# A change to a kernel

A Trainium2 kernel in raw Bass. Each change is traced through the code before it is run; then its result is given, and at the end why.

## The inputs

From the reference program:

~~~python
kernel_name = 'mk_early_fusion_d2_tok_img768_r4_f1f5f2'
~~~

The reference program's inputs, by name, type and shape:

~~~text
x: float32 [16, 3, 96, 96]
txt: float32 [16, 512, 192]
L0_tok_ln_w: float32 [3, 96, 96]
L0_tok_ln_b: float32 [3, 96, 96]
L0_tok_conv_w: float32 [3, 3, 1, 1]
L0_tok_conv_b: float32 [3]
L0_tok_proj_w: float32 [192, 768]
L0_tok_proj_b: float32 [192]
L0_tok_pos_emb: float32 [1, 36, 192]
L0_attn_W_qkv: float32 [192, 576]
L0_attn_W_proj: float32 [192, 192]
L0_attn_b_proj: float32 [192]
L0_attn_proj_mat: float32 [44, 16]
L0_ffn_Wqk: float32 [192, 384]
L0_ffn_bqk: float32 [384]
L0_ffn_Wv: float32 [3, 192, 64]
L0_ffn_bv: float32 [3, 64]
L0_ffn_conv_w: float32 [64, 1, 3]
L0_ffn_conv_b: float32 [64]
L0_ffn_glob: float32 [4, 64]
L0_ffn_pos_bias: float32 [64, 64]
L0_ffn_Wg1: float32 [192, 32]
L0_ffn_bg1: float32 [32]
L0_ffn_Wg2: float32 [32, 3]
L0_ffn_bg2: float32 [3]
L0_ffn_Wp: float32 [192, 192]
L0_ffn_bp: float32 [192]
L1_attn_wq: float32 [192, 192]
L1_attn_bq: float32 [192]
L1_attn_wk: float32 [192, 192]
L1_attn_bk: float32 [192]
L1_attn_wv: float32 [192, 192]
L1_attn_bv: float32 [192]
L1_attn_wo: float32 [192, 192]
L1_attn_bo: float32 [192]
L1_attn_th1_w: float32 [12, 12]
L1_attn_th1_b: float32 [12]
L1_attn_th2_w: float32 [12, 12]
L1_attn_th2_b: float32 [12]
L1_ffn_Ws: float32 [192, 9]
L1_ffn_bs: float32 [9]
L1_ffn_W1: float32 [9, 192, 768]
L1_ffn_b1: float32 [9, 768]
L1_ffn_W2: float32 [9, 768, 192]
L1_ffn_b2: float32 [9, 192]
~~~

## The kernel

This version passes the check below. Parts that the changes do not touch are left out, as marked.

~~~python
from contextlib import ExitStack
import concourse.bass as bass
from concourse import mybir
from concourse.alu_op_type import AluOpType as ALU
ACT = mybir.ActivationFunctionType
AX = mybir.AxisListType
F32, I32, U32 = mybir.dt.float32, mybir.dt.int32, mybir.dt.uint32
B = 16
IMG, PATCH, CH = 96, 16, 3
SIDE = IMG // PATCH
NPATCH = SIDE * SIDE
PIX = CH * PATCH * PATCH
NTXT = 512
N = NPATCH + NTXT
R = 110
T = 5
NP = R * T
LAST = N - R * (T - 1)
D = 192
C = 96
KC = D // C
H = 12
HD = D // H
M = 44
HM = H * M // KC
E0 = 3
HD0 = D // E0
HID = 32
# ... lines 29 to 31 left out
SL = 128
SLOT_TILES = (B * N + E1 * (SL - 1)) // SL
NEG = -1.0e30
QT = 10
QG = 9
NG = 5
GQ = QT * QG
NTILE = NP // QT
# ... lines 40 to 44 left out
PC = 64
NC = D // PC
# ... lines 47 to 56 left out
        self.sem, self.per, self.first = nc.alloc_semaphore(name), per, int(primed)
# ... lines 58 to 64 left out
class Count:
    def __init__(self, nc, name, first=0):
        self.sem, self.first = nc.alloc_semaphore(name), first
    def prime(self, eng):
        eng.sem_inc(self.sem, self.first)
    def at(self, base, k):
# ... lines 71 to 84 left out
def chunked(w):
    return w.rearrange("(c p) n -> p c n", c=KC)
def row(v):
    return v.rearrange("(a n) -> a n", a=1)
def setup(k, A):
    nc = k.nc
    k.wide = nc.alloc_sbuf_tensor("X", [128, B * T, D], F32)
    k.X = k.wide[0:R]
    k.ident = nc.alloc_sbuf_tensor("ident", [128, 128], F32)
# ... lines 94 to 96 left out
    k.PS = nc.alloc_psum_tensor("PS", [128, 8, 512], F32)
def early_weights(k, pf_ctx, ga_ctx):
    nc = k.nc
    def sb(ctx, name, shape):
# ... lines 101 to 109 stand in the diff
    ga.cw = sb(ga_ctx, "ga_cw", [HD0, 3])
    ga.cb = sb(ga_ctx, "ga_cb", [HD0, 1])
    pf.wK = sb(pf_ctx, "pf_wK", [128, NC, HM + D])
# ... lines 113 to 118 left out
    pf.mv = sb(pf_ctx, "pf_mv", [R, B * T, 2])
    pf.ve = sb(pf_ctx, "pf_ve", [R, B, T])
    pf.rstd = sb(pf_ctx, "pf_rstd", [R, B, T])
    pf.stat, pf.aggr, pf.var, pf.powed = (nc.alloc_semaphore("pf_" + n) for n in ("stat", "aggr", "var", "powed"))
def late_weights(k, ctx):
    nc = k.nc
    def sb(name, shape):
        return ctx.enter_context(nc.sbuf_tensor("w_" + name, shape, F32))
# ... lines 127 to 130 left out
    th.wv = sb("th_wv", [C + 1, KC, D])
# ... lines 132 to 135 left out
    th.one = sb("th_one", [128, 2])
# ... lines 137 to 155 left out
def patch_tokens(k, A):
    nc, X, PS = k.nc, k.X, k.PS
    KP = PIX // 128
# ... lines 159 to 161 left out
    with ExitStack() as ctx:
        def sb(name, shape):
            return ctx.enter_context(nc.sbuf_tensor("tk_" + name, shape, F32))
        feat = sb("feat", [C, HM])
        wqk = sb("wqk", [C, KC, 2 * D])
# ... lines 167 to 179 left out
        xn = sb("xn", [W3, 2, PIX])
        xT = sb("xT", [128, 2, KP, W3])
        y = sb("y", [W3, NG3, D])
        st = sb("st", [W3, NG3, 2, 6])
        mv = sb("mv", [W3, NG3, 2])
# ... lines 185 to 187 left out
        rstd = sb("rstd", [W3, NG3])
        shift = sb("shift", [W3, NG3])
        def sem(name):
            return nc.alloc_semaphore("tk_" + name)
        proj_in, w_in, ln_in, text_in = sem("proj_in"), sem("w_in"), sem("ln_in"), sem("text_in")
# ... lines 193 to 201 left out
        HC, PAIRS, HV = H // KC, H // 2, HD + 1
        PW = 2 * M + 1
        pieces = A["L0_attn_W_qkv"].rearrange("(c p) n -> p c n", p=PC)
        pf = k.pf
        with nc.Block() as block:
# ... lines 207 to 225 left out
            def _(sp):
# ... lines 227 to 427 left out
class Norm:
# ... lines 429 to 431 left out
        def sb(n, shape):
            return ctx.enter_context(nc.sbuf_tensor(name + n, shape, F32))
        self.st = sb("st", [R, T, 6])
        self.mv = sb("mv", [R, T, 2])
        self.ve = sb("ve", [R, T])
        self.rstd = sb("rstd", [R, T])
        self.xn = sb("xn", [R, T, D])
        self.xT = sb("xT", [C + 1, KC, NP])
# ... lines 440 to 466 left out
    def pe(self, pe, b):
        PS, ident = self.k.PS, self.k.ident
        for t in range(T):
            pe.wait_ge(self.xn_ready.sem, self.xn_ready.now(b, t + 1))
            for c in range(KC):
                bank, at = (c, t * R) if t < T - 1 else (2, c * R)
# ... lines 473 to 476 left out
        PS, W = self.k.PS, (T - 1) * R
# ... lines 478 to 483 left out
def kin(c):
    return C + 1 if c == KC - 1 else C
def performer(k, A):
    nc, X, PS, ident = k.nc, k.X, k.PS, k.ident
    EPS, HC, PAIRS = 1e-4, H // KC, H // 2
    HALF = 0.125 ** 0.5
    NT = B * T
# ... lines 491 to 494 left out
    PW, HV = 2 * M + 1, HD + 1
# ... lines 496 to 498 left out
    with ExitStack() as ctx:
        def sb(name, shape):
            return ctx.enter_context(nc.sbuf_tensor("pf_" + name, shape, F32))
        st, mv, ve, rstd = k.pf.st, k.pf.mv, k.pf.ve, k.pf.rstd
        xn = sb("xn", [R, 4, NC, 2, PC])
        xT = sb("xT", [128, 3, NC, NP])
# ... lines 505 to 524 left out
        fT = sb("fT", [2 * M, 2, PAIRS, R])
        z = sb("z", [128, 2, R])
        oT = sb("oT", [128, 2, 2, R])
        def sem(name):
            return nc.alloc_semaphore("pf_" + name)
        stat, aggr, var, powed = k.pf.stat, k.pf.aggr, k.pf.var, k.pf.powed
        xn_in = sem("xn_in")
        turned, xT_in = (sem(n) for n in ("turned", "xT_in"))
        spilled = [sem(f"spilled{i}") for i in range(3)]
        loaded = [sem(f"loaded{i}") for i in range(3)]
        halved, kvscaled = sem("halved"), sem("kvscaled")
# ... lines 536 to 544 stand in the diff
        oT_in, yprod, xadd = (sem(n) for n in ("oT_in", "yprod", "xadd"))
        STEPS = NT // 2
        KSTEPS = (NT + LAG) // 2 + 3
# ... lines 548 to 553 left out
        def cols(u):
            return slice(u % T * R, u % T * R + R)
        def qslot(u):
            return (B + u // T) % 3
        with nc.Block() as block:
            @block.sync
            def _(sp):
                def load(i):
# ... lines 562 to 567 left out
                    for s in {g % 3, i % 3}:
                        sp.wait_ge(spilled[s], 16 * len(range(s, done, 3)))
                    for a in range(2):
# ... lines 571 to 584 stand in the diff
                    sp.dma_start(ga.wg2[HID:HID + 1, e], row(A["L0_ffn_bg2"])).then_inc(ga_in, 16)
                sp.dma_start(ga.wpa[:], A["L0_ffn_Wp"][0:2 * HD0]).then_inc(ga_in, 16)
                sp.dma_start(ga.wpb[0:HD0], A["L0_ffn_Wp"][2 * HD0:D]).then_inc(ga_in, 16)
                sp.dma_start(ga.wpb[HD0:HD0 + 1], row(A["L0_ffn_bp"])).then_inc(ga_in, 16)
                sp.dma_start(ga.cw[:], A["L0_ffn_conv_w"].rearrange("d a w -> d (a w)")).then_inc(ga_in, 16)
                sp.dma_start(ga.cb[:], A["L0_ffn_conv_b"].rearrange("(d a) -> d a", a=1)).then_inc(ga_in, 16)
                for b in range(B):
# ... lines 592 to 594 left out
                    sp.dma_start(spill[b], xT[0:PC, b % 3].rearrange("p c n -> p (c n)")).then_inc(spilled[b % 3], 16)
                for i in range(1, B):
                    load(i)
                sp.wait_ge(text_in, 16 * (T + 1))
                sp.wait_ge(ga_in, NGA)
            @block.gpsimd
            def _(pool):
# ... lines 602 to 606 left out
                pool.wait_ge(filled, 3)
                pool.memset(oT[REST:REST + 1, :, 1, :], 1.0).then_inc(filled, 1)
                pool.wait_ge(filled, 4)
# ... lines 610 to 618 stand in the diff
                    if b >= 2:
                        pool.wait_ge(topped, b - 1)
                        pool.partition_all_reduce(stab[:, b - 2:b - 1], top[:, b - 2:b - 1], 128, bass.bass_isa.ReduceOp.max) \
# ... lines 622 to 626 left out
                def sums(t, i):
                    return parts(t, i)[:, :, :, HD:HV].broadcast_to([2 * M, PAIRS, 2, HD])
# ... lines 629 to 661 left out
            def _(dve):
# ... lines 663 to 795 left out
            def _(act):
# ... lines 797 to 856 left out
                def features(u):
                    if 0 <= u < NT:
# ... lines 859 to 861 left out
                        act.activation(fT[:, u % 2].rearrange("p (c j) n -> p c j n", c=KC),
                                       PS[0:2 * M, TB:TB + 2, 0:HC // 2 * R].rearrange("p c (j n) -> p c j n", n=R), ACT.Identity,
                                       bias=eps[0:2 * M, :]).then_inc(fT_in, 1)
# ... lines 865 to 876 left out
            def _(pe):
# ... lines 878 to 886 left out
                def keys(u):
# ... lines 888 to 891 left out
                    for c in range(NC):
                        for a in range(2):
                            half = slice(a * PC, (a + 1) * PC)
# ... lines 895 to 924 left out
                def queries(u):
# ... lines 926 to 932 left out
                    for c in range(NC):
                        for a in range(2):
                            half = slice(a * PC, (a + 1) * PC)
# ... lines 936 to 986 left out
def gated_attention(k, A):
    nc, X, PS, ident = k.nc, k.X, k.PS, k.ident
    SCALE = HD0 ** -0.5
    HALF = NP // 2
    PAIRS, KINDS = B // 2, 3
    STEP = T * KINDS
    NS = PAIRS * STEP
    TB, VB = 4, 6
    MISC = (5, 7)
    flat = PS[:].rearrange("p a n -> p (a n)")
    with ExitStack() as ctx:
# ... lines 998 to 1003 stand in the diff
        d2 = sb("d2", [MR, QH])
        blank, drawn, mixed, th_in = (nc.alloc_semaphore("ga_" + n) for n in ("blank", "drawn", "mixed", "th_in"))
        NTH = 16 * (2 * NC + 4 + 6 * H + 5 + 1 + 2 + 2)
        st = sb("st", [R, B, T, 6])
# ... lines 1008 to 1015 stand in the diff
        gd = sb("gd", [R, 2 * T, E0])
        ge = sb("ge", [R, 2 * T, E0])
        g = sb("g", [R, 2 * T, E0])
        kept = sb("kept", [R, 2 * T, E0])
        m01 = sb("m01", [R, 2 * T])
        w = sb("w", [R, 2, 2 * T, E0])
        q01 = sb("q01", [128, 2, 2, NP + 2])
        qc = sb("qc", [HD0, 2, 2, NP])
        side = sb("side", [HD0, 2, N])
        k01 = sb("k01", [128, 2, 2, NP])
        q2 = sb("q2", [128, 2, NP])
        k2 = sb("k2", [128, 2, NP])
# ... lines 1028 to 1034 left out
        c2 = sb("c2", [HD0 + 1, 2, 2, R])
        def sem(name):
            return nc.alloc_semaphore("ga_" + name)
        ready = sem("ready")
        stat, aggr, var, powed, xn_in = (sem(n) for n in ("stat", "aggr", "var", "powed", "xn_in"))
        given = [sem(f"given{i}") for i in range(2)]
        taken = [sem(f"taken{i}") for i in range(2)]
# ... lines 1042 to 1046 left out
        pv, comb, added = (sem(n) for n in ("pv", "comb", "added"))
        def place(n):
            return n // STEP, n % STEP // KINDS, n % KINDS
        def keys(t):
            return min((t + 1) * R, N)
        def bank_of(n, u):
            return 2 * u if place(n)[1] == T - 1 else 2 * (n % 2) + u
        def span(n):
            p, t, kind = place(n)
            d = t * R
            if t == T - 1:
                return flat[0:R, 0:2048].rearrange("p (u n) -> p u n", u=2)[:, :, d:keys(t)]
            return PS[0:R, 2 * (n % 2):2 * (n % 2) + 2, d:keys(t)]
        def scores(n, u):
# ... lines 1061 to 1073 stand in the diff
        def outs(n):
            m = n - OUT
            return m if 0 <= m < NS and m % KINDS == KINDS - 1 else None
        def spare(n):
            return NS - 11 <= n < NS - 1
        FIRST = -STEP
        END = NS + OUT + 1
        number = {}
        count = 0
        for n in range(FIRST, END):
            for piece in pieces(n):
                number[n, piece] = count
# ... lines 1086 to 1096 left out
        for (n, piece), m in number.items():
# ... lines 1098 to 1101 left out
        def wait_taken(eng, key):
            m = slots[key]
            eng.wait_ge(taken[m % 2], m // 2 + 1)
        def nth(p, i):
            return 2 * p + i
        with nc.Block() as block:
            @block.sync
            def _(sp):
# ... lines 1110 to 1123 left out
                for h in range(H):
                    for s in range(2):
                        p = s * 64 + h * QH
                        sp.dma_start(th2[p:p + QH, :], A["attn1_th2_wT"][h:h + 1].broadcast_to([QH, H])).then_inc(th_in, 16)
                        sp.dma_start(th.b1[p:p + QH, :], row(A["L1_attn_th1_b"])[:, h:h + 1].broadcast_to([QH, 1])).then_inc(th_in, 16)
# ... lines 1129 to 1131 left out
                for s in range(2):
                    sp.dma_start(th2[s * 64 + HQ:s * 64 + HQ + 1, :], row(A["L1_attn_th2_b"])).then_inc(th_in, 16)
                sp.dma_start(th.wo[HD:HD + 1, 1, :], row(A["L1_attn_bo"])).then_inc(th_in, 16)
                sp.wait_ge(th_in, NTH)
            @block.gpsimd
            def _(pool):
# ... lines 1138 to 1142 left out
                def convolve(p, i, part):
# ... lines 1144 to 1146 left out
                    src, dst = q01[0:HD0, s, i], qc[:, s, i, 0:N]
                    if part == 0:
                        for j in range(2):
                            wait_taken(pool, (p, ("Q", i, j)))
                        if p >= 2:
                            pool.wait_ge(score, STEP * (p - 1))
                        if done:
                            pool.wait_ge(convd, done)
                        pool.tensor_scalar(dst, src[:, 1:N + 1], cw[:, 1:2], cb[:, 0:1], ALU.mult, ALU.add)
                        pool.tensor_scalar(side[:, 0], src[:, 0:N], cw[:, 0:1], None, ALU.mult).then_inc(convd, 1)
                    elif part == 1:
                        pool.tensor_scalar(side[:, 1], src[:, 2:N + 2], cw[:, 2:3], None, ALU.mult)
                        pool.wait_ge(convd, done + 1)
                        pool.tensor_tensor(dst, dst, side[:, 0], ALU.add).then_inc(convd, 1)
# ... lines 1161 to 1185 stand in the diff
                pool.memset(d3[:], 0.0).then_inc(drawn, 1)
                pool.memset(th.one[:], 0.0).then_inc(drawn, 1)
# ... lines 1188 to 1190 left out
                pool.affine_select(out=th.one[:, 1:2], in_=th.one[:, 1:2], compare_op=ALU.not_equal, fill=1.0, base=-HD,
# ... lines 1192 to 1196 left out
                for s in range(2):
                    pool.affine_select(out=d3[:, H, :], in_=d3[:, H, :], compare_op=ALU.not_equal, fill=float(N),
                                       base=-(64 * s + HQ), pattern=[[0, QH]], channel_multiplier=1).then_inc(drawn, 1)
                    pool.wait_ge(drawn, 6 + s)
                for n in range(FIRST, END):
                    s = n % STEP
                    if 0 <= n < NS:
                        p, t, kind = place(n)
# ... lines 1205 to 1216 left out
            def _(dve):
# ... lines 1218 to 1221 left out
                def aggregate(p, j):
                    if p < PAIRS:
                        b, t = 2 * p + j // T, j % T
                        dve.wait_ge(stat, 2 * T * p + j + 1)
                        dve.bn_aggr(mv[:, b, t, :], st[:, b, t, :]).then_inc(aggr, 1)
                        if j == 2 * T - 1:
                            dve.wait_ge(aggr, 2 * T * (p + 1))
                            dve.tensor_scalar(ve[:, p], mv[:, 2 * p:2 * p + 2, :, 1], 1e-5, None, ALU.add).then_inc(var, 1)
                def norm(p, j):
                    if p < PAIRS and j < 2 * T:
                        b, t = 2 * p + j // T, j % T
                        m = 2 * T * p + j
                        if j == 0:
                            dve.wait_ge(powed, p + 1)
# ... lines 1236 to 1243 stand in the diff
                    m = number[n, piece]
                    bank = MISC[m % 2]
                    if kind == "E":
                        dve.wait_ge(given[m % 2], m // 2 + 1)
                        if p >= 2 and j == 0:
# ... lines 1249 to 1256 stand in the diff
                        def images(a):
                            return a[:].rearrange("p (i t) -> p i t", i=2)
# ... lines 1259 to 1261 left out
                        dve.tensor_tensor(gd[:].rearrange("p (i t) e -> p i t e", i=2), lg,
                                          images(gm).unsqueeze(3).broadcast_to([R, 2, T, E0]), ALU.subtract).then_inc(taken[m % 2], 1)
                def wide(a):
                    return a[:].unsqueeze(2).broadcast_to([R, 2 * T, E0])
                def gates_first(p):
                    if p >= PAIRS:
                        return
                    base = 15 * p
                    def done(ins, at):
                        ins.then_inc(gate, 1)
                        dve.wait_ge(gate, base + at)
# ... lines 1273 to 1281 left out
                def gates_last(p):
# ... lines 1283 to 1285 left out
                    def done(ins, at):
                        ins.then_inc(gate, 1)
                        dve.wait_ge(gate, base + at)
# ... lines 1289 to 1312 left out
                for n in range(FIRST, END):
# ... lines 1314 to 1326 left out
                    if 0 <= m < NS:
                        _, t, kind = place(m)
# ... lines 1329 to 1353 left out
                    if 0 <= n < NS:
                        _, t, kind = place(n)
# ... lines 1356 to 1358 left out
                        ww = w[:, p % 2, kind * T + t, 0:2] if kind < 2 else w[:, p % 2, t::T, 2]
                        dve.tensor_tensor(rw[:, n % 4, :], rw[:, n % 4, :], ww, ALU.mult).then_inc(weighed, 1)
                    m = outs(n)
                    if m is not None:
                        mp, t, _ = place(m)
                        i = number[n, "out"]
                        xs = X[:, 2 * mp * T + t:(2 * mp + 1) * T + t + 1:T, :]
                        dve.wait_ge(given[i % 2], i // 2 + 1)
                        dve.tensor_tensor(xs, PS[0:R, MISC[i % 2], 0:2 * D].rearrange("p (i d) -> p i d", i=2), xs, ALU.add) \
                           .then_inc(taken[i % 2], 1)
            @block.scalar
# ... lines 1370 to 1376 stand in the diff
                    bank = MISC[m % 2]
                    s = p % 2
                    act.wait_ge(given[m % 2], m // 2 + 1)
                    nn = HALF if j == 0 else N - HALF
# ... lines 1381 to 1406 stand in the diff
                    ps = pieces(n)
                    if s == 9 and p + 1 < PAIRS:
                        wait_taken(act, (p + 1, ("L", 0, 0)))
                        act.activation(ge[:], gd[:], ACT.Exp).then_inc(gexp, 1)
                    for u in range(2):
                        m = n - TURN
                        if 0 <= m < NS:
                            t = place(m)[1]
                            tiles = min(t + 1, 4)
                            act.wait_ge(turned, 2 * m + u + 1)
                            if m >= 2:
                                act.wait_ge(pv, m - 1)
                            act.activation(PT[:, m % 2, u, 0:tiles, :], PS[0:R, TB, 0:tiles * R].rearrange("p (t n) -> p t n", n=R),
                                           ACT.Copy).then_inc(turned_in, 1)
# ... lines 1421 to 1429 left out
                    for piece in ps[2:]:
                        take(n, piece)
                    if s == 10 and p + 1 < PAIRS:
                        act.wait_ge(gate, 15 * (p + 1) + 8)
                        act.activation(ge[:], gd[:], ACT.Exp).then_inc(gexp, 1)
                    if late(n):
                        m = n - TURN
                        i = number[n, "late"]
                        act.wait_ge(given[i % 2], i // 2 + 1)
                        act.activation(PT[0:LAST, m % 2, :, T - 1, :], PS[0:LAST, MISC[i % 2], 0:2 * R]
                                       .rearrange("p (u n) -> p u n", u=2), ACT.Copy).then_inc(taken[i % 2], 1)
            @block.tensor
            def _(pe):
                def begin(m):
# ... lines 1444 to 1495 stand in the diff
                    if m or u:
                        pe.wait_ge(turned_in, 2 * m + u)
                    for kt in range(min(t + 1, 4)):
                        ins = pe.transpose(PS[0:R, TB, kt * R:(kt + 1) * R], P[:, m % 4, u, kt * R:(kt + 1) * R], ident[0:R, 0:R])
                    ins.then_inc(turned, 1)
                def turn_late(m, i):
                    bank = begin(i)
                    for u in range(2):
                        ins = pe.transpose(PS[0:LAST, bank, u * R:(u + 1) * R], P[:, m % 4, u, (T - 1) * R:N], ident[0:R, 0:R])
                    ins.then_inc(given[i % 2], 1)
                def produce(m, i):
# ... lines 1507 to 1513 stand in the diff
                    ins.then_inc(given[i % 2], 1)
                def score_pair(n):
# ... lines 1516 to 1522 stand in the diff
                            wait_taken(pe, (p, ("K", 0, j)))
                    if n % STEP == 1:
                        pe.wait_ge(convd, 3 * nth(p, 1) + 3)
                        for j in range(2):
                            wait_taken(pe, (p, ("K", 1, j)))
                    if n % STEP == 2:
                        for i in range(2):
                            for j in range(2):
                                wait_taken(pe, (p, ("E", i, j)))
                    if n and (t == T - 1 or place(n - 1)[1] == T - 1):
                        pe.wait_ge(exped, 2 * n)
                    elif n >= 2:
                        pe.wait_ge(exped, 2 * n - 2)
                    lo, hi = slice(0, HD0), slice(HD0, 128)
# ... lines 1537 to 1542 left out
                    for a, b in ((0, min(nk, 512)), (512, nk)):
                        if a < b:
                            for u in range(2):
                                at = 512 * bank_of(n, u)
                                ins = pe.matmul(flat[0:R, at + a:at + b], qs[u], ks[u][:, a:b], start=True, stop=True)
                    ins.then_inc(score, 1)
                def values(m):
                    p, t, kind = place(m)
# ... lines 1551 to 1554 left out
                    if m % STEP < KINDS:
                        for i in range(1 if kind == 0 else 2):
                            for j in range(3):
                                wait_taken(pe, (p, ("V", i, j)))
                    if m >= 1:
                        pe.wait_ge(comb, m)
                    for kt in range(t + 1):
                        r = rows(kt)
                        for u in range(2):
                            i, e = (kind, u) if kind < 2 else (u, 2)
                            ins = pe.matmul(PS[u * HD0:(u + 1) * HD0, VB, 0:R], v[0:r, s, i, kt, e * HD0:(e + 1) * HD0],
                                            PT[0:r, m % 2, u, kt, :], start=kt == 0, stop=kt == t)
                    ins.then_inc(pv, 1)
                def stream(count):
                    for _ in range(count):
# ... lines 1570 to 1576 stand in the diff
                        if n == TURN:
# ... lines 1578 to 1587 stand in the diff
                        produce(outs(n), number[n, "out"])
                    if spare(n):
                        i = number[n, "spare"]
                        bank = begin(i)
                        pe.matmul(PS[:, bank, 0:D], ident[0:C, :], wqk[0:C, 0, 0:D], start=True, stop=True).then_inc(given[i % 2], 1)
                        pe.matmul(PS[:, bank, D:2 * D], ident[0:C, :], wqk[0:C, 0, D:2 * D], start=True, stop=True).then_inc(taken[i % 2], 1)
# ... lines 1594 to 1599 left out
def talking_heads(k, A, logits, tokens, turned, wz, bz, xz):
    nc, X, PS, ident = k.nc, k.X, k.PS, k.ident
    HALF, HK = NP // 2, N // 2
    NT = B * NTILE
# ... lines 1604 to 1608 left out
    wq, wk, wv, wo, ws, th1, b1, one, mix = (k.th.wq, k.th.wk, k.th.wv, k.th.wo, k.th.ws, k.th.th1, k.th.b1, k.th.one, k.th.mix)
    with ExitStack() as ctx:
        def sb(name, shape):
            return ctx.enter_context(nc.sbuf_tensor("th_" + name, shape, F32))
        st = sb("st", [R, 2, T, 6])
        mv = sb("mv", [R, 2, T, 2])
        ve = sb("ve", [R, 2, T])
        rstd = sb("rstd", [R, 2, T])
        xn = sb("xn", [R, T, D])
        xT = sb("xT", [C + 1, KC, NP])
# ... lines 1619 to 1630 left out
        def sem(name):
            return nc.alloc_semaphore("th_" + name)
        ready = sem("ready")
        var, powed, xn_in = sem("var"), sem("powed"), sem("xn_in")
        rvar, rpowed, ra_in, rn_in = sem("rvar"), sem("rpowed"), sem("ra_in"), sem("rn_in")
        stat = sem("stat")
        largest, bias, recip, scaled = sem("largest"), sem("bias"), sem("recip"), sem("scaled")
        qg_in, score, prob, mixed, p2_in, pv, summed = (sem(n) for n in
                                                        ("qg_in", "score", "prob", "mixed", "p2_in", "pv", "summed"))
        spread = sem("spread")
        done = {x: sem(x + "_done") for x in "YXRQKVL"}
        taken = {x: sem(x + "_taken") for x in "YXRQKVL"}
# ... lines 1643 to 1681 left out
        with nc.Block() as block:
            @block.sync
            def _(sp):
# ... lines 1685 to 1708 left out
            def _(pool):
# ... lines 1710 to 1717 left out
                for b, i, n in STEPS:
                    m = n + SB + 1
                    if is_tile(m):
                        im, at = m // NTILE, m % NTILE * QT
# ... lines 1722 to 2032 left out
def experts(k, A, out, late):
    nc, X, PS, ident = k.nc, k.X, k.PS, k.ident
    NT, HT, HALF = B * T, B * T // 2, NP // 2
# ... lines 2036 to 2040 left out
        def sb(name, shape, dt=F32, side="left"):
            return ctx.enter_context(nc.sbuf_tensor("ex_" + name, shape, dt, side=side))
# ... lines 2043 to 2065 left out
        def sem(name):
            return nc.alloc_semaphore("ex_" + name)
# ... lines 2068 to 2084 left out
            tiles = tmp("tiles", [R, E1])
# ... lines 2086 to 2324 left out
                    def spread(a, g, n):
                        return a[:, g * GC:(g + 1) * GC].unsqueeze(2).broadcast_to([R, GC, n])
# ... lines 2327 to 2478 left out
def build(nc, A, out, stages=99):
# ... lines 2480 to 2482 left out
    pf_ctx, ga_ctx, late = ExitStack(), ExitStack(), ExitStack()
# ... lines 2484 to 2526 left out
~~~

## The check

Each version is built for the chip and then run in the instruction-level simulator with its race detector on. The run must end, and the outputs must be finite and agree with the reference within bounds. A version can fail by a data race, a semaphore race, a deadlock, NaN or inf, wrong values, a read of memory that it has not written, or a refusal by the build. The simulator fills memory that was never written with NaN and refuses most reads of bytes that still belong to an earlier tile.

## Change 1, to the kernel above

~~~diff
--- before.py
+++ after.py
@@ -101,9 +101,12 @@
         return ctx.enter_context(nc.sbuf_tensor("w_" + name, shape, F32, side="right"))
     k.pf, k.ga = Core(), Core()
     pf, ga = k.pf, k.ga
-    ga.wqk = sb(ga_ctx, "ga_wqk", [C + 1, KC, 2 * D])
-    ga.wv = sb(ga_ctx, "ga_wv", [C + 1, KC, D])
-    ga.wg1 = sb(ga_ctx, "ga_wg1", [C + 1, KC, HID])
+    ga.wqk = sb(ga_ctx, "ga_wqk", [128, 2, 2 * D])
+    ga.wv = sb(ga_ctx, "ga_wv", [128, 2, D])
+    ga.wg1 = sb(ga_ctx, "ga_wg1", [128, 2, HID])
+    ga.bqk = sb(ga_ctx, "ga_bqk", [128, 3])
+    ga.bv = sb(ga_ctx, "ga_bv", [R, D])
+    ga.bg1 = sb(ga_ctx, "ga_bg1", [4 * HID, 1])
     ga.wg2 = sb(ga_ctx, "ga_wg2", [PC + HID, 2 * E0])
     ga.wpa = sb(ga_ctx, "ga_wpa", [2 * HD0, D])
     ga.wpb = sb(ga_ctx, "ga_wpb", [HD0 + 1, D])
@@ -536,9 +539,9 @@
         kprod, ksq, kmax, kexp, kdiag = (sem(n) for n in ("kprod", "ksq", "kmax", "kexp", "kdiag"))
         lowest, topped, stabbed, warg, wexp = (sem(n) for n in ("lowest", "topped", "stabbed", "warg", "wexp"))
         weighted, kvacc, rawc, kvown, vsum, vsown = (sem(n) for n in ("weighted", "kvacc", "rawc", "kvown", "vsum", "vsown"))
-        text_in, ga_in, warmed = (sem(n) for n in ("text_in", "ga_in", "warmed"))
+        text_in, ga_in, warmed, scaled_w = (sem(n) for n in ("text_in", "ga_in", "warmed", "scaled_w"))
         ga = k.ga
-        NGA = 16 * (4 * 2 + 2 * E0 + 2 + 4 + 3 + 2)
+        NGA = 16 * (4 * 4 + 4 * E0 + 3 + 4 + 4 + 3 + 2)
         filled, ready, gm, gsub, gexp = (sem(n) for n in ("filled", "ready", "gm", "gsub", "gexp"))
         qprod, qsq, qmax, qdiag, qadd, qsub, qexp = (sem(n) for n in ("qprod", "qsq", "qmax", "qdiag", "qadd", "qsub", "qexp"))
         fturn, fT_in, kvmade, num, recip = (sem(n) for n in ("fturn", "fT_in", "kvmade", "num", "recip"))
@@ -571,14 +574,20 @@
                         sp.dma_start(xT[a * PC:(a + 1) * PC, (B + i) % 3].rearrange("p c n -> p (c n)"), spill[i]) \
                           .then_inc(loaded[i % 3], 16)
                 text(k, sp, A, range(B // 2, B), text_in)
+                def spread(to, w):
+                    sp.dma_start(to[:, 0], w[0:128]).then_inc(ga_in, 16)
+                    for a in range(2):
+                        sp.dma_start(to[a * PC:(a + 1) * PC, 1], w[128:D]).then_inc(ga_in, 16)
                 for src, n, dst in ((0, 128, 0), (D, 128, 128), (128, 64, 256), (D + 128, 64, 320)):
-                    sp.dma_start(ga.wqk[0:C, :, dst:dst + n], chunked(A["L0_ffn_Wqk"])[:, :, src:src + n]).then_inc(ga_in, 16)
-                    sp.dma_start(ga.wqk[C:C + 1, KC - 1, dst:dst + n], row(A["L0_ffn_bqk"])[:, src:src + n]).then_inc(ga_in, 16)
+                    spread(ga.wqk[:, :, dst:dst + n], A["L0_ffn_Wqk"][:, src:src + n])
+                    sp.dma_start(ga.bqk[dst % 128:dst % 128 + n, dst // 128:dst // 128 + 1],
+                                 A["L0_ffn_bqk"][src:src + n].rearrange("(p a) -> p a", a=1)).then_inc(ga_in, 16)
                 for e in range(E0):
-                    sp.dma_start(ga.wv[0:C, :, e * HD0:(e + 1) * HD0], chunked(A["L0_ffn_Wv"][e])).then_inc(ga_in, 16)
-                    sp.dma_start(ga.wv[C:C + 1, KC - 1, e * HD0:(e + 1) * HD0], row(A["L0_ffn_bv"][e])).then_inc(ga_in, 16)
-                sp.dma_start(ga.wg1[0:C], chunked(A["L0_ffn_Wg1"])).then_inc(ga_in, 16)
-                sp.dma_start(ga.wg1[C:C + 1, KC - 1, :], row(A["L0_ffn_bg1"])).then_inc(ga_in, 16)
+                    spread(ga.wv[:, :, e * HD0:(e + 1) * HD0], A["L0_ffn_Wv"][e])
+                    sp.dma_start(ga.bv[:, e * HD0:(e + 1) * HD0], row(A["L0_ffn_bv"][e]).broadcast_to([R, HD0])).then_inc(ga_in, 16)
+                spread(ga.wg1, A["L0_ffn_Wg1"])
+                for q in range(4):
+                    sp.dma_start(ga.bg1[q * HID:(q + 1) * HID], A["L0_ffn_bg1"].rearrange("(p a) -> p a", a=1)).then_inc(ga_in, 16)
                 for i in range(2):
                     e = slice(i * E0, (i + 1) * E0)
                     sp.dma_start(ga.wg2[i * PC:i * PC + HID, e], A["L0_ffn_Wg2"]).then_inc(ga_in, 16)
@@ -610,9 +619,11 @@
                 for b in range(B + 2):
                     if b == 4:
                         pool.wait_ge(ga_in, NGA)
-                        for c, s in ((C + 1, slice(128, 256)), (C + 1, slice(320, 384))):
-                            pool.tensor_scalar(ga.wqk[0:c, KC - 1, s], ga.wqk[0:c, KC - 1, s], HD0 ** -0.5, None, ALU.mult)
-                            pool.tensor_scalar(ga.wqk[0:C, 0, s], ga.wqk[0:C, 0, s], HD0 ** -0.5, None, ALU.mult)
+                        for w in (ga.wqk[:, :, 128:256], ga.wqk[:, :, 320:384], ga.bqk[:, 1:2]):
+                            pool.tensor_scalar(w, w, HD0 ** -0.5, None, ALU.mult).then_inc(scaled_w, 1)
+                        pool.wait_ge(scaled_w, 3)
+                        pool.tensor_scalar(ga.bqk[PC:128, 2:3], ga.bqk[PC:128, 2:3], HD0 ** -0.5, None, ALU.mult).then_inc(scaled_w, 1)
+                        pool.wait_ge(scaled_w, 4)
                     if 0 < b < B:
                         pool.wait_ge(var, b + 1)
                         pool.tensor_tensor(rstd[:, b, :], ve[:, b, :], k.mhalf[0:R, 0:T], ALU.pow).then_inc(powed, 1)
@@ -998,6 +1009,7 @@
         def sb(name, shape):
             return ctx.enter_context(nc.sbuf_tensor("ga_" + name, shape, F32))
         wqk, wv, wg1, wg2, wpa, wpb, cw, cb = (k.ga.wqk, k.ga.wv, k.ga.wg1, k.ga.wg2, k.ga.wpa, k.ga.wpb, k.ga.cw, k.ga.cb)
+        bqk, bv, bg1 = k.ga.bqk, k.ga.bv, k.ga.bg1
         th = k.th
         th2 = sb("th2", [MR, H])
         d3 = sb("d3", [MR, H + 1, QH])
@@ -1008,8 +1020,8 @@
         mv = sb("mv", [R, B, T, 2])
         ve = sb("ve", [R, PAIRS, 2, T])
         rstd = sb("rstd", [R, PAIRS, 2, T])
-        xn = sb("xn", [R, 4, D])
-        xT = sb("xT", [C + 1, 2, KC, NP])
+        xn = sb("xn", [R, 4, 2 * 128])
+        xT = sb("xT", [128, 2, 2, NP])
         g1 = sb("g1", [PC + HID, NP])
         gm = sb("gm", [R, 2 * T])
         gs = sb("gs", [R, 2 * T])
@@ -1061,13 +1073,18 @@
             t = place(n)[1]
             at = 512 * bank_of(n, u)
             return flat[0:R, at:at + keys(t)]
-        PLAN = ((("X", 0, 0),), (("X", 0, 1),), (("X", 0, 2),), (("X", 1, 0),), (("X", 1, 1), ("Q", 0, 0)),
-                (("X", 1, 2), ("Q", 0, 1)), (("H", 0, 0), ("K", 0, 0)), (("K", 0, 1),), (("L", 0, 0), ("E", 0, 0)),
-                (("E", 0, 1), ("Q", 1, 0)), (("Q", 1, 1), ("K", 1, 0)), (("K", 1, 1), ("E", 1, 0)), (("E", 1, 1), ("V", 0, 0)),
-                (("V", 0, 1), ("V", 0, 2)), (("V", 1, 0), ("V", 1, 1), ("V", 1, 2)))
+        def both(kind, i):
+            return (kind, i, 0), (kind, i, 1)
+        def one(kind, i=0, j=0):
+            return ((kind, i, j),)
+        PLAN = ((one("X", 0, 0),), (one("X", 0, 1),), (one("X", 0, 2),), (one("X", 1, 0), both("Q", 0)), (one("X", 1, 1),),
+                (one("X", 1, 2),), (one("H"), both("K", 0)), (both("Q", 1),), (one("L"), both("K", 1)), (both("E", 0),),
+                (both("E", 1),), (both("V", 0),), (both("V", 1),), ((("V", 0, 2), ("V", 1, 2)),), ())
         TURN, GIVE, TAKE, OUT = 2, 3, 4, 5
+        def groups(n):
+            return PLAN[n % STEP] if n // STEP + 1 < PAIRS else ()
         def pieces(n):
-            return PLAN[n % STEP] if n // STEP + 1 < PAIRS else ()
+            return tuple(piece for group in groups(n) for piece in group)
         def late(n):
             m = n - TURN
             return 0 <= m < NS and place(m)[1] == T - 1
@@ -1161,25 +1178,23 @@
                     else:
                         pool.wait_ge(convd, done + 2)
                         pool.tensor_tensor(dst, dst, side[:, 1], ALU.add).then_inc(convd, 1)
-                pool.memset(xT[C:C + 1], 1.0).then_inc(ready, 1)
-                pool.wait_ge(ready, 1)
                 power(0)
                 pool.wait_ge(powed, 1)
                 pool.memset(q01[:, :, :, 0:1], 0.0).then_inc(ready, 1)
+                pool.wait_ge(ready, 1)
+                pool.memset(q01[:, :, :, N + 1:NP + 2], 0.0).then_inc(ready, 1)
                 pool.wait_ge(ready, 2)
-                pool.memset(q01[:, :, :, N + 1:NP + 2], 0.0).then_inc(ready, 1)
+                pool.memset(qc[:, :, :, N:NP], 0.0).then_inc(ready, 1)
                 pool.wait_ge(ready, 3)
-                pool.memset(qc[:, :, :, N:NP], 0.0).then_inc(ready, 1)
+                pool.memset(q2[:, :, N:NP], 0.0).then_inc(ready, 1)
                 pool.wait_ge(ready, 4)
-                pool.memset(q2[:, :, N:NP], 0.0).then_inc(ready, 1)
-                pool.wait_ge(ready, 5)
                 pool.wait_ge(xn_in, 2 * T)
                 pool.memset(g1[HID:PC], 0.0).then_inc(ready, 1)
+                pool.wait_ge(ready, 5)
+                pool.memset(g1[HID:HID + 1], 1.0).then_inc(ready, 1)
                 pool.wait_ge(ready, 6)
-                pool.memset(g1[HID:HID + 1], 1.0).then_inc(ready, 1)
+                pool.memset(c2[HD0:HD0 + 1], 1.0).then_inc(ready, 1)
                 pool.wait_ge(ready, 7)
-                pool.memset(c2[HD0:HD0 + 1], 1.0).then_inc(ready, 1)
-                pool.wait_ge(ready, 8)
                 pool.memset(th.wo[:], 0.0).then_inc(blank, 1)
                 pool.memset(th2[:], 0.0).then_inc(blank, 1)
                 pool.memset(th.b1[:], 0.0).then_inc(blank, 1)
@@ -1236,8 +1251,10 @@
                         if m >= 4:
                             bb, tt = (m - 4) // T, (m - 4) % T
                             wait_taken(dve, (bb // 2, ("X", bb % 2, tt // 2)))
-                        dve.tensor_scalar(xn[:, m % 4, :], X[:, b * T + t, :], mv[:, b, t, 0:1], rstd[:, p, b % 2, t:t + 1],
-                                          ALU.subtract, ALU.mult).then_inc(xn_in, 1)
+                        dve.tensor_scalar(xn[:, m % 4, 0:D], X[:, b * T + t, :], mv[:, b, t, 0:1], rstd[:, p, b % 2, t:t + 1],
+                                          ALU.subtract, ALU.mult)
+                        dve.tensor_scalar(xn[:, m % 4, D:2 * 128], X[:, b * T + t, 128:D], mv[:, b, t, 0:1],
+                                          rstd[:, p, b % 2, t:t + 1], ALU.subtract, ALU.mult).then_inc(xn_in, 1)
                 def take(n, piece):
                     kind, i, j = piece
                     p = n // STEP + 1
@@ -1249,8 +1266,18 @@
                             dve.wait_ge(score, STEP * (p - 1))
                         nn = HALF if j == 0 else N - HALF
                         half = slice(i * HD0, (i + 1) * HD0)
-                        dve.tensor_copy(q2[half, p % 2, j * HALF:j * HALF + nn], PS[0:HD0, bank, 0:nn])
-                        dve.tensor_copy(k2[half, p % 2, j * HALF:j * HALF + nn], PS[HD0:128, bank, 0:nn]).then_inc(taken[m % 2], 1)
+                        dve.tensor_scalar(q2[half, p % 2, j * HALF:j * HALF + nn], PS[0:HD0, bank, 0:nn], bqk[0:HD0, 2:3], None,
+                                          ALU.add)
+                        dve.tensor_scalar(k2[half, p % 2, j * HALF:j * HALF + nn], PS[HD0:128, bank, 0:nn], bqk[HD0:128, 2:3], None,
+                                          ALU.add).then_inc(taken[m % 2], 1)
+                    if kind == "V":
+                        dve.wait_ge(given[m % 2], m // 2 + 1)
+                        if p >= 2 and j == 0:
+                            dve.wait_ge(pv, STEP * (p - 1))
+                        tiles = 2 if j < 2 else 1
+                        dve.tensor_tensor(v[:, p % 2, i, 2 * j:2 * j + tiles, :],
+                                          PS[0:R, bank, 0:tiles * D].rearrange("p (t d) -> p t d", t=tiles),
+                                          bv[:].unsqueeze(1).broadcast_to([R, tiles, D]), ALU.add).then_inc(taken[m % 2], 1)
                     if kind == "L":
                         dve.wait_ge(given[m % 2], m // 2 + 1)
                         lg = PS[0:R, bank, 0:2 * T * E0].rearrange("p (t i e) -> p i t e", i=2, e=E0)
@@ -1370,7 +1397,7 @@
             def _(act):
                 def take(n, piece):
                     kind, i, j = piece
-                    if kind in "EL":
+                    if kind in "ELV":
                         return
                     p = n // STEP + 1
                     m = number[n, piece]
@@ -1381,26 +1408,22 @@
                     if kind == "X":
                         tiles = 2 if j < 2 else 1
                         at = 2 * j * R
-                        ins = act.activation(xT[0:C, i, :, at:at + tiles * R].rearrange("p c (t n) -> p t c n", n=R),
-                                             PS[0:C, bank, 0:tiles * KC * R].rearrange("p (t c n) -> p t c n", t=tiles, c=KC), ACT.Copy)
+                        ins = act.activation(xT[:, i, :, at:at + tiles * R].rearrange("p c (t n) -> p t c n", n=R),
+                                             PS[:, bank, 0:tiles * KC * R].rearrange("p (t c n) -> p t c n", t=tiles, c=KC), ACT.Copy)
                     elif kind == "H":
                         for q in range(4):
                             ins = act.activation(g1[q // 2 * PC:q // 2 * PC + HID, q % 2 * HALF:(q % 2 + 1) * HALF],
-                                                 PS[q * HID:(q + 1) * HID, bank, 0:HALF], ACT.Relu)
+                                                 PS[q * HID:(q + 1) * HID, bank, 0:HALF], ACT.Relu,
+                                                 bias=bg1[q * HID:(q + 1) * HID, :])
                     elif kind == "Q":
                         if p >= 2 and j == 0:
                             act.wait_ge(score, STEP * (p - 1))
-                        ins = act.activation(q01[:, s, i, 1 + j * HALF:1 + j * HALF + nn], PS[:, bank, 0:nn], ACT.Copy)
+                        ins = act.activation(q01[:, s, i, 1 + j * HALF:1 + j * HALF + nn], PS[:, bank, 0:nn], ACT.Identity,
+                                             bias=bqk[:, 0:1])
                     elif kind == "K":
                         if p >= 2 and j == 0:
                             act.wait_ge(score, STEP * (p - 1))
-                        ins = act.activation(k01[:, s, i, j * HALF:(j + 1) * HALF], PS[:, bank, 0:HALF], ACT.Copy)
-                    else:
-                        if p >= 2 and j == 0:
-                            act.wait_ge(pv, STEP * (p - 1))
-                        tiles = 2 if j < 2 else 1
-                        ins = act.activation(v[:, s, i, 2 * j:2 * j + tiles, :], PS[0:R, bank, 0:tiles * D]
-                                             .rearrange("p (t d) -> p t d", t=tiles), ACT.Copy)
+                        ins = act.activation(k01[:, s, i, j * HALF:(j + 1) * HALF], PS[:, bank, 0:HALF], ACT.Identity, bias=bqk[:, 1:2])
                     ins.then_inc(taken[m % 2], 1)
                 for n in range(FIRST, END):
                     s, p = n % STEP, n // STEP
@@ -1444,52 +1467,64 @@
                     if m >= 2:
                         pe.wait_ge(taken[m % 2], m // 2)
                     return MISC[m % 2]
-                def give(n, piece):
-                    kind, i, j = piece
+                def give(n, group):
+                    kind, i, j = group[0]
                     p = n // STEP + 1
-                    m = number[n, piece]
-                    bank = begin(m)
-                    at = slice(j * HALF, (j + 1) * HALF)
-                    tiles = range(2 * j, min(2 * j + 2, T))
-                    def half(wc, rows_out):
-                        for c in range(KC):
-                            ins = pe.matmul(PS[0:rows_out, bank, 0:HALF], wc(c), xT[0:kin(c), i, c, at], start=c == 0, stop=c == KC - 1)
-                        return ins
+                    ms = [number[n, piece] for piece in group]
+                    banks = [begin(m) for m in ms]
+                    bank = banks[0]
                     if kind == "X":
-                        for t in tiles:
+                        for t in range(2 * j, min(2 * j + 2, T)):
                             q = 2 * T * p + T * i + t
                             pe.wait_ge(xn_in, q + 1)
-                            for c in range(KC):
-                                x0 = ((t - 2 * j) * KC + c) * R
-                                ins = pe.transpose(PS[0:C, bank, x0:x0 + R], xn[:, q % 4, c * C:(c + 1) * C], ident[0:R, 0:R])
+                            for c in range(2):
+                                x0 = ((t - 2 * j) * 2 + c) * R
+                                ins = pe.transpose(PS[:, bank, x0:x0 + R], xn[:, q % 4, c * 128:(c + 1) * 128], ident[0:R, 0:R])
+                        ins.then_inc(given[ms[0] % 2], 1)
+                        return
+                    for ii in range(2) if kind == "H" or j == 2 else (i,):
+                        for jj in range(3):
+                            wait_taken(pe, (p, ("X", ii, jj)))
+                    if kind == "H":
+                        for q in range(4):
+                            at = slice(q % 2 * HALF, (q % 2 + 1) * HALF)
+                            pe.matmul(PS[q * HID:(q + 1) * HID, bank, 0:HALF], wg1[:, 0, :], xT[:, q // 2, 0, at], start=True, stop=False)
+                        for q in range(4):
+                            at = slice(q % 2 * HALF, (q % 2 + 1) * HALF)
+                            ins = pe.matmul(PS[q * HID:(q + 1) * HID, bank, 0:HALF], wg1[0:PC, 1, :], xT[0:PC, q // 2, 1, at],
+                                            start=False, stop=True)
+                        ins.then_inc(given[ms[0] % 2], 1)
+                    elif kind == "L":
+                        pe.wait_ge(ready, 6)
+                        wait_taken(pe, (p, ("H", 0, 0)))
+                        for t in range(T):
+                            ins = pe.matmul(PS[0:R, bank, t * 2 * E0:(t + 1) * 2 * E0], g1[:, t * R:(t + 1) * R], wg2[:],
+                                            start=True, stop=True)
+                        ins.then_inc(given[ms[0] % 2], 1)
+                    elif kind == "V":
+                        def where(g):
+                            _, gi, gj = group[g]
+                            return [(gi, t, slice((t - 2 * gj) * D, (t - 2 * gj + 1) * D)) for t in range(2 * gj, min(2 * gj + 2, T))]
+                        for g in range(2):
+                            for at, (ii, t, cols) in enumerate(where(g)):
+                                pe.matmul(PS[0:R, banks[g], cols], xT[:, ii, 0, t * R:(t + 1) * R], wv[:, 0, :],
+                                          start=at == 0, stop=False, skip_group_check=True)
+                        for at in range(len(where(0))):
+                            for g in range(2):
+                                half = slice(g * PC, (g + 1) * PC)
+                                ii, t, cols = where(g)[at]
+                                ins = pe.matmul(PS[0:R, banks[g], cols], xT[half, ii, 1, t * R:(t + 1) * R], wv[half, 1, :],
+                                                start=False, stop=at == len(where(0)) - 1, skip_group_check=True)
+                                if at == len(where(0)) - 1:
+                                    ins.then_inc(given[ms[g] % 2], 1)
                     else:
-                        for ii in range(2) if kind == "H" else (i,):
-                            for jj in range(3):
-                                wait_taken(pe, (p, ("X", ii, jj)))
-                        pe.wait_ge(ready, 1)
-                        if kind == "H":
-                            for c in range(KC):
-                                for q in range(4):
-                                    ins = pe.matmul(PS[q * HID:(q + 1) * HID, bank, 0:HALF], wg1[0:kin(c), c, :],
-                                                    xT[0:kin(c), q // 2, c, q % 2 * HALF:(q % 2 + 1) * HALF], start=c == 0, stop=c == KC - 1)
-                        elif kind == "Q":
-                            ins = half(lambda c: wqk[0:kin(c), c, 0:128], 128)
-                        elif kind == "K":
-                            ins = half(lambda c: wqk[0:kin(c), c, 128:256], 128)
-                        elif kind == "E":
-                            ins = half(lambda c: wqk[0:kin(c), c, 256:384], 128)
-                        elif kind == "L":
-                            pe.wait_ge(ready, 7)
-                            wait_taken(pe, (p, ("H", 0, 0)))
-                            for t in range(T):
-                                ins = pe.matmul(PS[0:R, bank, t * 2 * E0:(t + 1) * 2 * E0], g1[:, t * R:(t + 1) * R], wg2[:],
-                                                start=True, stop=True)
-                        else:
-                            for t in tiles:
-                                for c in range(KC):
-                                    ins = pe.matmul(PS[0:R, bank, (t - 2 * j) * D:(t - 2 * j + 1) * D], xT[0:kin(c), i, c, t * R:(t + 1) * R],
-                                                    wv[0:kin(c), c, :], start=c == 0, stop=c == KC - 1)
-                    ins.then_inc(given[m % 2], 1)
+                        w = slice("QKE".index(kind) * 128, ("QKE".index(kind) + 1) * 128)
+                        for g in range(2):
+                            pe.matmul(PS[:, banks[g], 0:HALF], wqk[:, 0, w], xT[:, i, 0, g * HALF:(g + 1) * HALF], start=True, stop=False)
+                        for g in range(2):
+                            half = slice(g * PC, (g + 1) * PC)
+                            pe.matmul(PS[:, banks[g], 0:HALF], wqk[half, 1, w], xT[half, i, 1, g * HALF:(g + 1) * HALF],
+                                      start=False, stop=True).then_inc(given[ms[g] % 2], 1)
                 def turn(m, u):
                     t = place(m)[1]
                     pe.wait_ge(scaled, 2 * m + u + 1)
@@ -1507,7 +1542,7 @@
                     p, t, _ = place(m)
                     bank = begin(i)
                     pe.wait_ge(comb, m + 1)
-                    pe.wait_ge(ready, 8)
+                    pe.wait_ge(ready, 7)
                     for a in range(2):
                         pe.matmul(PS[0:R, bank, a * D:(a + 1) * D], c01[:, a, m // KINDS % 2, :], wpa[:], start=True, stop=False)
                         ins = pe.matmul(PS[0:R, bank, a * D:(a + 1) * D], c2[:, a, m // KINDS % 2, :], wpb[:], start=False, stop=True)
@@ -1516,7 +1551,7 @@
                     p, t, kind = place(n)
                     s, d, nk = p % 2, t * R, keys(t)
                     if n == 0:
-                        pe.wait_ge(ready, 5)
+                        pe.wait_ge(ready, 4)
                     if n % STEP == 0:
                         pe.wait_ge(convd, 3 * nth(p, 0) + 3)
                         for j in range(2):
@@ -1570,7 +1605,7 @@
                         pe.matmul(PS[:, VB, 0:2 * D], ident[0:C, :], wqk[0:C, 0, :], start=True, stop=True)
                 stream(6)
                 for n in range(FIRST, END):
-                    ps = pieces(n)
+                    gs = groups(n)
                     for u in range(2):
                         if 0 <= n - TURN < NS:
                             turn(n - TURN, u)
@@ -1578,10 +1613,8 @@
                             stream(1 + u)
                         if FIRST <= n < FIRST + 3 and u == 1:
                             stream(1)
-                        if u < len(ps):
-                            give(n, ps[u])
-                    for piece in ps[2:]:
-                        give(n, piece)
+                        if u < len(gs):
+                            give(n, gs[u])
                     if late(n):
                         turn_late(n - TURN, number[n, "late"])
                     if outs(n) is not None:
~~~

### Trace

1. The hunks in order.
 - `early_weights`: `wqk`, `wv`, `wg1` become [128, 2, ...]; new `bqk` [128, 3], `bv` [R, D], `bg1` [128, 1].
 - Performer semaphores: new `scaled_w`; `NGA` changes.
 - Sync loads: `spread` plus bias DMAs, all on `ga_in`.
 - Pool scaling at `b == 4`: `wqk`, `bqk`, `scaled_w`.
 - Gated setup: aliases; `xn` [R, 4, 256], `xT` [128, 2, 2, NP].
 - `PLAN`, `groups`, `pieces`.
 - Pool memsets: the `ready` numbering drops by one.
 - DVE norm: two writes to `xn`.
 - DVE take: E adds a bias, V is new.
 - ACT take: V goes; H, Q, K get a bias.
 - PE `give`: a group per call on banks 5 and 7, row halves.
 - Waits on `ready` in `produce` and `score_pair`; the PE loop uses `groups`.

2. Space. `wqk` has 2*384*4 = 3072 bytes per partition as before, and `wv` and `wg1` also keep their size. `bqk`, `bv`, `bg1` add 12+768+4 bytes. `xn` grows from 3072 to 4096 bytes; `xT` stays at 4400. The growth is under 2 KiB and the total cannot be formed.

3. Is `NGA` met exactly? `spread` issues 3 DMAs. `wqk`: 4*(3+1) = 16. `wv`: E0*(3+1) = 12. `wg1`: 3, `bg1`: 4. Then `wg2` with its bias 4, `wpa`/`wpb` 3, `cw`/`cb` 2. The constant lists `4*4 + 4*E0 + 3 + 4 + 4 + 3 + 2`, the same 44 transfers. For `bqk`, dst 0, 128, 256, 320 gives rows 0:128 column 0, 0:128 column 1, 0:64 column 2, 64:128 column 2. Every byte is written. `wqk` chunk 1 holds weight rows 128..191 in both partition halves.

4. Scaling. K columns 128:256 and 320:384, bias column 1, and rows 64:128 of column 2 are scaled once each. That matches k01 and the K half of E, the latter in `PS[HD0:128]`. The regions are disjoint, so Pool needs no order among them. `scaled_w` reaches 3, then 4, and both waits are met. The Q parts stay unscaled, as before.

5. `xn`. The second `tensor_scalar` writes columns 192:256 from `X[..., 128:D]`, 64 each. Transposed chunk 0 is features 0..127; chunk 1 holds features 128..191 on partitions 0:64 and again on 64:128. Only the second write increments `xn_in`: can PE read the first too early? The Trainium skill's PSUM page calls the VectorE queue strict FIFO, but for a same-engine read of fresh output the Vector page demands a semaphore. Here the reader is PE and the increment is on the later DVE instruction, whose completion follows the earlier one's on that queue. `wait_taken(dve, (bb // 2, ("X", ...)))` precedes both writes, so slot reuse is covered.

6. X pieces. The largest `x0` is (1*2+1)*110 = 330, and 440 columns fit the 512 of a bank. Output is 128 partitions; ACT copies all of them into `xT`. No row is left unwritten, so removing the ones row and its wait leaves no reader: all K=128 and K=64 matmuls take bias elsewhere. Reuse of `xT` by the next pair: ACT waits on `given` from transposes that PE issues after the old V matmuls, and the skill has matmuls complete in program order.

7. `ready`. Memsets now count: q01 edge 1, q01 tail 2, qc 3, q2 4, g1 zero 5, g1 one 6, c2 7. `score_pair` waits 4, L waits 6, `produce` waits 7. All name the right memset. Any use of `ready` in omitted lines cannot be judged.

8. `PLAN` has 15 entries, the last empty, with 26 pieces per pair: X 6, Q 4, H 1, K 4, L 1, E 4, V 6. At most two groups per step match `if u < len(gs)`. Consecutive numbers in a pair give different parities, hence banks 5 and 7.

9. First trips for blocking. At n = -15, -14, -13, X(0,0..2) get numbers 0, 1, 2. At n = -12: X(1,0)=3, Q(0,0)=4, Q(0,1)=5. `begin(4)` waits `taken[0] >= 2` (0 and 2), `begin(5)` waits `taken[1] >= 2` (1 and 3). Number 3 is taken by ACT as the first piece of the same step. Is that circular? The older step with three V pieces made the same demand on ACT. H with K(0) at s=6 repeats it.

10. At s=8, K(1,1) waits for L, which DVE takes in the same step. PE has already given L. The printed DVE tail, `weighed` and `outs`, has no takes after it, so takes precede the weighting of score n. E at s=9,10 and V at 11..13 wait on DVE's previous step at most. The out piece at s=10 waits for E(1,0) and at s=13 for V(0,2) in the same step. Could DVE sit in `gates_last` before those takes while ACT waits for a score that PE issues later? The DVE loop lines placing `gates_last` are left out, so this remains an open possibility, not a finding.

11. Matmul flags. QKE: a K=128 `start=True` into each bank, then rows 0:64 into bank g=0 and rows 64:128 into g=1, `start=False`. The PSUM page warns that different row tiles must not write one bank together; each bank gets only one half. H writes four quadrants with `start=True`, and zero regions are per quadrant, so they do not clear one another. Its second chunk uses rows 0:64 only.

12. V. The first matmul in a bank has `start=True` and clears the bits of the whole bank over all quadrants of R=110. The second tile, columns 192:384, has `start=False` and finds its bits clear: it overwrites. The halves then add on set bits. Are stale sums added? No, the clear precedes on the same queue. For the last group each bank holds one tile, t=4, columns 0:192, and `given` fires for each bank at `at == 0`.

13. V waits. Group (0,0),(0,1) waits X of i=0; j=2 waits both images. DVE writes v after `given`, and for p >= 2 the wait `pv >= 15*(p-1)` at j=0 covers the old pair; later pieces follow on DVE. `values` waits for all `taken` V slots by number, so the change of engine is harmless.

14. Operand legality. `tensor_tensor` for V has one PSUM input and one SBUF input, fp32. E uses `bqk` rows equal to the PSUM rows, one pointer scalar. ACT H uses bias rows q*32, matching the input. Identity and Relu accept a bias. Earlier Q writes at s=3 and s=7 wait on the score count of pair p-2, and `convolve` still waits by slot key. Score steps 0..2 wait for K and E by key, all given by s=10.

15. Weighing. No certain fault was found. The riskiest new access is the V accumulation with a single clear per bank; `start=at == 0` followed by the row halves on separate banks closes it. The remaining doubt is a cycle through the unseen DVE order at s=8 and s=10, then hidden space. The forecast is a pass.

Verdict before the run: it passes the check (chance of passing: 80 in 100).

### Result

The version passed the check. It also gave the right result on a Trainium2 chip.

## Why change 1 passed

A near version failed with a data race:

~~~text
RaceCondition: Serialization hazard (Pool instruction with Q7 core 4 reading SBUF partitions 64-79 then Pool instruction with Q7 core 0 reading SBUF partitions 64-79): the earlier instruction is Pool instruction #55 and engine Pool is only synchronized with Pool instructions through #47 when the current instruction issues; two Q7 cores both reading, or both writing, the same 16 SBUF partitions at the same time can corrupt data and hang the Pool engine (seen on trn2 hardware). Make the Pool engine wait for the earlier instruction's completion before it issues the current one.
Earlier instruction:
[cut]
~~~

From that version to this one:

~~~diff
--- before.py
+++ after.py
@@ -540,5 +540,5 @@
         lowest, topped, stabbed, warg, wexp = (sem(n) for n in ("lowest", "topped", "stabbed", "warg", "wexp"))
         weighted, kvacc, rawc, kvown, vsum, vsown = (sem(n) for n in ("weighted", "kvacc", "rawc", "kvown", "vsum", "vsown"))
-        text_in, ga_in, warmed = (sem(n) for n in ("text_in", "ga_in", "warmed"))
+        text_in, ga_in, warmed, scaled_w = (sem(n) for n in ("text_in", "ga_in", "warmed", "scaled_w"))
         ga = k.ga
         NGA = 16 * (4 * 4 + 4 * E0 + 3 + 4 + 4 + 3 + 2)
@@ -620,6 +620,9 @@
                     if b == 4:
                         pool.wait_ge(ga_in, NGA)
-                        for w in (ga.wqk[:, :, 128:256], ga.wqk[:, :, 320:384], ga.bqk[:, 1:2], ga.bqk[PC:128, 2:3]):
-                            pool.tensor_scalar(w, w, HD0 ** -0.5, None, ALU.mult)
+                        for w in (ga.wqk[:, :, 128:256], ga.wqk[:, :, 320:384], ga.bqk[:, 1:2]):
+                            pool.tensor_scalar(w, w, HD0 ** -0.5, None, ALU.mult).then_inc(scaled_w, 1)
+                        pool.wait_ge(scaled_w, 3)
+                        pool.tensor_scalar(ga.bqk[PC:128, 2:3], ga.bqk[PC:128, 2:3], HD0 ** -0.5, None, ALU.mult).then_inc(scaled_w, 1)
+                        pool.wait_ge(scaled_w, 4)
                     if 0 < b < B:
                         pool.wait_ge(var, b + 1)
~~~

The place most likely to break is the Pool scaling at `b == 4`. Three `tensor_scalar` operations cover `ga.wqk` and `ga.bqk` slices that start at partition 0, so core 4 serves partitions 64-79. The fourth operand, `ga.bqk[PC:128, 2:3]`, starts at partition 64, so core 0 serves 64-79.

The near version ran all four in one loop without waits. Its message names core 4 reading 64-79, then core 0 reading 64-79, with Pool synchronized only through #47 while the earlier instruction was #55. The later one is likely the start-64 operation, and #55 likely one of the three before it; the printed part does not show which.

Here `.then_inc(scaled_w, 1)` on each of the three and `pool.wait_ge(scaled_w, 3)` complete them before the map changes. `pool.wait_ge(scaled_w, 4)` does the same before the `rstd` power operation on `k.mhalf[0:R, 0:T]`, which starts at 0 again; leaving out only that wait was not run.

The rule is the message's: two cores must not both read, or both write, the same 16 partitions at once, even in different bytes. The Trainium skill's GPSIMD page supports its basis, that consecutive Pool instructions are not a barrier between cores. The chip result was right for this version; the near version on a chip was not run.

The trace in hindsight. The forecast was right, but the trace passed over the deciding risk.

Step 4 is false: "The regions are disjoint, so Pool needs no order among them." All four operands include partitions 64-79, through core 4 for the three that start at 0 and core 0 for the one that starts at 64, and order is required. It found both waits satisfiable without seeing what they prevent.

Step 2 is false: "`xT` stays at 4400". It is 2*2*550*4 = 8800 bytes per partition, before and after.

Step 15's forecast rested on the V accumulation instead. Step 10 rested partly on left-out DVE lines; the pass settles its deadlock doubt, and the build settles the space total left open in step 2.

To carry over. When a change adds a Pool compute instruction whose operand starts at another partition than its neighbours', map cores to partitions from each start and check for a completion wait on both sides, even where the bytes are disjoint.
